# A change to a kernel

A Trainium2 kernel in raw Bass. Each change is traced through the code before it is run; then its result is given, and at the end why.

## The inputs

From the reference program:

~~~python
kernel_name = 'mk_adj_ffn_d2_adj_r2_9cb751'
~~~

The reference program's inputs, by name, type and shape:

~~~text
x: float32 [4096, 128]
adj: int32 [4096, 4096]
L0_gnn_W: float32 [128, 128]
L0_gnn_a: float32 [256, 1]
L0_ffn_weight: float32 [128, 128]
L0_ffn_bias: float32 [128]
L1_gnn_W: float32 [128, 128]
L1_gnn_a: float32 [256, 1]
L1_ffn_Wg: float32 [128, 8]
L1_ffn_bg: float32 [8]
L1_ffn_bias: float32 [8]
L1_ffn_W1: float32 [8, 128, 256]
L1_ffn_b1: float32 [8, 256]
L1_ffn_W2: float32 [8, 256, 128]
L1_ffn_b2: float32 [8, 128]
~~~

## The kernel

This version passes the check below. Parts that the changes do not touch are left out, as marked.

~~~python
from contextlib import ExitStack
from dataclasses import dataclass
from typing import Callable
import numpy as np
import concourse.bass as bass
from concourse import mybir
F32 = mybir.dt.float32
F16 = mybir.dt.float16
F8 = mybir.dt.float8e4
U8 = mybir.dt.uint8
U16 = mybir.dt.uint16
U32 = mybir.dt.uint32
# ... lines 13 to 16 left out
N = 4096
P = 128
F = 128
TILES = N // P
GROUPS = 4
SUB = 4
PANELS = TILES // SUB
PW = SUB * P
LAST_PANEL = range(TILES - SUB, TILES)
# ... lines 26 to 32 left out
V_SCALE = 256.0
LOW = 2048.0
# ... lines 35 to 45 left out
PART_GROUPS = tuple((n + SUB - 1) // SUB for n in PART_TILES)
# ... lines 47 to 51 left out
SLOT_GROUPS = sum(PART_GROUPS)
# ... lines 53 to 55 left out
@dataclass
class Experts:
    sync: Callable
    gpsimd: Callable
    tensor: Callable
    scalar: Callable
# ... lines 62 to 67 stand in the diff
    adj_g = adj.rearrange("(b c q s) (g k) -> c s g q b k", b=GROUPS, c=PANELS, q=32, s=SUB, g=GROUPS)
    with ExitStack() as ctx:
        def sb(name, shape, dt):
            return ctx.enter_context(nc.sbuf_tensor(name, shape, dt))
        def wait_alone(eng, semaphore, value):
            eng.wait_ge(semaphore, value)
# ... lines 74 to 84 stand in the diff
        prep_w = nc.dram_tensor("prep_w", [P, 2 * F + 2], F32)
        xs = nc.dram_tensor("xs", [sum(PART_ROWS), ROW], F16)
        ys = nc.dram_tensor("ys", [2 * N + SLOT_TILES * P, F], F32)
        mask = sb("mask", [P, PANELS, PANELS, PW * SUB], U8)
        X = sb("X", [P, TILES, F], F32)
        V = [sb(f"V{m}", [P, TILES, VCOLS], F16) for m in range(2)]
        val1 = V[1][:].rearrange("p t c -> p (t c)").bitcast(F32).rearrange("p (t c) -> p t c", t=TILES)
        val = val1[:, :, 0:F]
        s1_row = sb("s1_row", [P, 2, PW], F32)
        ident = sb("ident", [P, P], F32)
        S12 = sb("S12", [P, 2, TILES], F32)
# ... lines 96 to 98 left out
        AC = sb("AC", [P, 2, TILES], F32)
        BD = sb("BD", [P, 2, TILES], F32)
# ... lines 101 to 113 left out
        turned = sb("turned", [P, PANELS, P], U32)
        work = sb("work", [P, 20640], U8)
# ... lines 116 to 120 left out
        def carve(buf):
            o = [0]
            def take(shape, dt=F32, size=4):
                r = at(buf, o[0], shape, dt, size)
                o[0] += int(np.prod(shape)) * size
                return r
            return take
        PS = ctx.enter_context(nc.psum_tensor("PS", [P, 8, 512], F32))
# ... lines 129 to 135 left out
        next_loaded = sem("next_loaded")
# ... lines 137 to 160 left out
        rows_loaded = [sem(f"row_loaded{k}") for k in range(2)]
        rows_out = sem("rows_out")
        all_gates = [sem(f"gates{k}") for k in range(2)]
        all_gates_last = [sem(f"gates_last{k}") for k in range(2)]
        def gate(w, j, subs):
            for s in subs:
                last = nc.vector.tensor_scalar(gate8[j % 2][:, :, s], s1_row[:, w % 2, :],
                                               neg_s2[:, SUB * j + s:SUB * j + s + 1], float(ONE_BYTE),
                                               ALU.is_gt, ALU.mult)
            return last
        def act_gate(w, j, subs=(SUB - 1,)):
            for s in subs:
                last = nc.scalar.activation(gate8[j % 2][:, :, s], s1_row[:, w % 2, :], ACT.Relu, scale=BIG,
                                            bias=s2_big[:, SUB * j + s:SUB * j + s + 1])
# ... lines 175 to 182 stand in the diff
                ins.then_inc(chain, 1)
                dve.wait_ge(chain, n[0])
            nc.vector.tensor_tensor(mean[:, t], stats[:, t, 1], stats[:, t, 4], ALU.add)
            nc.vector.tensor_tensor(tmp[:, 1, t], stats[:, t, 2], stats[:, t, 5], ALU.add)
            link(nc.vector.tensor_tensor(tmp[:, 0, t], stats[:, t, 1], stats[:, t, 4], ALU.subtract))
            nc.vector.tensor_scalar(mean[:, t], mean[:, t], 0.5, None, ALU.mult)
            link(nc.vector.tensor_tensor(tmp[:, 0, t], tmp[:, 0, t], tmp[:, 0, t], ALU.mult))
            link(nc.vector.scalar_tensor_tensor(tmp[:, 0, t], tmp[:, 0, t], F / 4.0, tmp[:, 1, t], ALU.mult, ALU.add))
            nc.vector.tensor_scalar(tmp[:, 0, t], tmp[:, 0, t], 1.0 / F, EPS, ALU.mult, ALU.add).then_inc(var_ready, 1)
            if between:
                between()
            dve.wait_ge(root_ready, 1)
            link(nc.vector.reciprocal(rstd[:, t], tmp[:, 2, t]))
            link(nc.vector.tensor_tensor(tmp[:, 3, t], rstd[:, t], rstd[:, t], ALU.mult))
            link(nc.vector.tensor_tensor(tmp[:, 3, t], tmp[:, 3, t], tmp[:, 0, t], ALU.mult))
            link(nc.vector.tensor_scalar(tmp[:, 3, t], tmp[:, 3, t], -0.5, 1.5, ALU.mult, ALU.add))
            link(nc.vector.tensor_tensor(rstd[:, t], rstd[:, t], tmp[:, 3, t], ALU.mult))
# ... lines 200 to 202 left out
        def flat(buf):
            return buf.rearrange("p a b -> p (a b)")
        def linker(eng, semaphore):
            n = [0]
            def link(ins):
                n[0] += 1
# ... lines 209 to 217 stand in the diff
        b2_rows = take_raw([F])
        b2_p = take_raw([F], F16, 2)
        Wg_p = [take_raw([E], F16, 2) for _ in range(2)]
# ... lines 221 to 226 left out
        home8 = take_raw([TILES])
# ... lines 228 to 230 left out
        iota_m = take_raw([FIRST * SUB])
        order8 = take_raw([E, E])
# ... lines 233 to 238 stand in the diff
        mask_flat = mask[:].rearrange("p a b c -> p (a b c)")
        panel_bytes = PANELS * PW * SUB
        take_route = carve(mask_flat[:, 0:panel_bytes])
        take_weights = carve(mask_flat[:, panel_bytes:3 * panel_bytes])
        take = carve(mask_flat[:, 3 * panel_bytes:])
# ... lines 244 to 246 left out
        logits = take_route([TILES, E])
        top8 = take_route([TILES, 8])
# ... lines 249 to 451 left out
        def pad_experts(sp, part):
            sp.wait_ge(ends_ready, part + 1)
            _, rows = nc.values_load_multi_w_load_instructions(
# ... lines 455 to 491 left out
        def tile_ends(dve, part, link):
# ... lines 493 to 503 left out
            link(nc.vector.tensor_scalar(keep_f[:, cols], left_f[:, cols], lane, None, ALU.is_gt))
# ... lines 505 to 519 stand in the diff
            W_sum = take([2, 3])
# ... lines 521 to 523 left out
            W_ext = (W_back[:, 0, :], W1_ext)[layer]
# ... lines 525 to 570 stand in the diff
                b = 2 + 2 * (q % 2)
# ... lines 572 to 574 left out
            @block.sync
            def _(sp):
                if layer == 0:
                    half = PANELS // 2
                    def load_x(h):
                        for g in range(GROUPS):
                            xv = X[32 * g:32 * g + 32].rearrange("p (c s) f -> p c (s f)", s=SUB)
                            sp.dma_start(xv[:, half * h:half * h + half], x_g[g][:, half * h:half * h + half])\
                                .then_inc(x_loaded[h], 16)
                    load_x(0)
                    sp.dma_start(W_in[:, 0, :], W0).then_inc(loaded, 16)
                    sp.dma_start(W_in[:, 1, :], W1).then_inc(loaded, 16)
# ... lines 587 to 599 left out
            def _(pool):
                if layer == 0:
                    nc.gpsimd.memset(val1[:, :, F], 1.0)
                    nc.gpsimd.memset(ident[:], 0.0).then_inc(ident_ready, 1)
                    pool.wait_ge(ident_ready, 1)
                    nc.gpsimd.affine_select(out=ident[:], in_=ident[:], compare_op=ALU.not_equal, fill=1.0,
                                            base=0, pattern=[[-1, P]], channel_multiplier=1).then_inc(ident_ready, 1)
                    for h in range(2):
                        pool.wait_ge(x_loaded[h], 16 * GROUPS)
                        load_adj(pool, 0, h)
                    for c in range(PANELS):
                        pool.wait_ge(mr_ready, 1 + c // SUB)
                        t = SUB * c
                        nc.gpsimd.tensor_scalar(val[:, t, :], X[:, t, :], mean[:, t:t + 1], rstd[:, t:t + 1],
                                                ALU.subtract, ALU.mult).then_inc(val_in_pool, 1)
                        if c in (1, 3, 5):
# ... lines 616 to 622 stand in the diff
                            pool.wait_ge(stats_read, 1)
                        nc.gpsimd.tensor_tensor(tiles(c), tiles(c), bias_row.rearrange("p (o f) -> p o f", o=1)
                                                .to_broadcast((P, SUB, F)), ALU.add).then_inc(bias_in, 1)
            @block.tensor
            def _(pe):
                if layer == 0:
                    pe.wait_ge(ident_ready, 2)
                    pe.wait_ge(loaded, 16 * 5)
                    nc.tensor.transpose(PS[:, 6, 0:P], W_in[:, 0, :], ident[:])
                    nc.tensor.transpose(PS[:, 6, P:2 * P], W_in[:, 1, :], ident[:]).then_inc(weights_T, 1)
                    pe.wait_ge(centred, 1)
# ... lines 634 to 638 left out
                    last.then_inc(centred_T, 1)
                def to_T(q):
                    k, c = chunks[q]
                    if layer == 0 and c % (PANELS // 2) == 0:
# ... lines 643 to 648 stand in the diff
                        last = nc.tensor.transpose(bank_T(q)[:, s * P:s * P + P], X[:, SUB * c + s, :], ident[:])
                    last.then_inc(turned_done, 1)
                to_T(0)
                if layer == 0:
                    pe.wait_ge(prepared, 1)
                for q, (k, c) in enumerate(chunks):
# ... lines 655 to 660 stand in the diff
                            pe.wait_ge(s12_in, c2 + 1)
                        pe.wait_ge(val_in if k2 else x_added, c2 + 1)
# ... lines 663 to 666 left out
                    last.then_inc(prod_done, 1)
                pe.wait_ge(pmax, 1)
# ... lines 669 to 674 stand in the diff
                                            ident[:], start=True, stop=True)
                last.then_inc(row0_done, 1)
            def outs(act, q):
                c = chunks[q][1]
                act.wait_ge(prod_done, q + 1)
                nc.scalar.copy(S12[:, :, SUB * c:SUB * c + SUB].rearrange("p k s -> p s k"),
                               products(q)[:, :, F:F + 2]).then_inc(s12_in, 1)
                if layer == 1:
# ... lines 683 to 689 stand in the diff
            def normalise_last(act, c):
                act.wait_ge(mr_ready, 1 + c // SUB)
# ... lines 692 to 694 left out
                last.then_inc(val_in_act, 1)
            @block.scalar
            def _(act):
                if layer == 0:
                    act.wait_ge(ident_ready, 2)
                    nc.scalar.activation(spare[:, 0:1], ident[:, 0:1], ACT.Sqrt)
                    act.wait_ge(weights_T, 1)
                    nc.scalar.copy(W_T[:, 0:2, :].rearrange("p k f -> p (k f)"), PS[:, 6, 0:2 * P])\
                        .then_inc(weights_in, 1)
                    act.wait_ge(centred_T, 1)
                    nc.scalar.copy(W_back[:, :, 0:F], PS[:, 7, 0:2 * P].rearrange("p (k f) -> p k f", k=2))
                    nc.scalar.copy(Wf_back, PS[:, 7, 2 * P:3 * P])
# ... lines 707 to 721 stand in the diff
                        if c == 1:
# ... lines 723 to 727 left out
                        if c == 2:
                            root(act, 1)
# ... lines 730 to 735 left out
                act.wait_ge(args_ready, 1)
                nc.scalar.activation(BD[:, 0, :], warg[:, 2, :], ACT.Exp).then_inc(exps_ready, 1)
# ... lines 738 to 748 stand in the diff
                    q = step[0, c]
                    if layer == 0:
                        normalise(val[:, SUB * c + 1, :], SUB * c + 1).then_inc(val_in, 1)
                        dve.wait_ge(val_in_pool, c + 1)
                    dve.wait_ge(prod_done, q + 1)
                    if layer == 1:
                        dve.wait_ge(bias_in, c + 1)
                    else:
                        dve.wait_ge(s12_in, c + 1)
                        dve.wait_ge(val_in, c + 1)
                        dve.wait_ge(val_in_act, c + 1)
# ... lines 760 to 763 left out
                    last.then_inc(x_added, 1)
                def statistics(tiles):
                    for t in tiles:
                        last = nc.vector.bn_stats(stats[:, t, :], X[:, t, :])
                    return last
                if layer == 0:
                    dve.wait_ge(x_loaded[0], 16 * GROUPS)
                    statistics(range(TILES // 2)).then_inc(stats_read, 1)
                    dve.wait_ge(loaded, 16 * 5)
                    dve.wait_ge(weights_in, 1)
                    nc.vector.tensor_reduce(W_sum[:, 0, :], W_T, AX.X, ALU.add).then_inc(summed_w, 1)
                    dve.wait_ge(summed_w, 1)
                    nc.vector.tensor_scalar(W_sum[:, 1, :], W_sum[:, 0, :], 1.0 / F, None, ALU.mult)\
                        .then_inc(summed_w, 1)
                    dve.wait_ge(summed_w, 2)
                    nc.vector.tensor_tensor(W_c, W_T, W_sum[:, 1, :].rearrange("p (k o) -> p k o", o=1)
                                            .to_broadcast((P, 3, F)), ALU.subtract).then_inc(centred, 1)
                    def second_half():
                        dve.wait_ge(x_loaded[1], 16 * GROUPS)
                        statistics(range(TILES // 2, TILES)).then_inc(stats_read, 1)
# ... lines 784 to 790 stand in the diff
                    turn(dve, 0, 0)
                    add(0)
                    factors_of(1, lambda: add(1))
                    for c in range(2, PANELS - 1):
                        if c % 2 == 0:
# ... lines 796 to 813 stand in the diff
                                        .to_broadcast((P, 2, TILES)), ALU.mult).then_inc(s12_scaled, 1)
                dve.wait_ge(s12_scaled, 1)
                nc.vector.tensor_reduce(smax[:, 0:1], S12[:, 1, :], AX.X, ALU.max).then_inc(pmax, 1)
                nc.vector.tensor_scalar(neg_s2[:], S12[:, 1, :], -1.0, None, ALU.mult)
                nc.vector.tensor_scalar(s2_big[:], S12[:, 1, :], BIG, None, ALU.mult).then_inc(neg_ready, 1)
                dve.wait_ge(max_done, 1)
                nc.vector.tensor_reduce(smax[:, 1:2], PS[:, 0, 0:P], AX.X, ALU.max).then_inc(allmax, 1)
                dve.wait_ge(neg_ready, 1)
                dve.wait_ge(allmax, 1)
                nc.vector.tensor_scalar(warg[:, 2, :], S12[:, 1, :], smax[:, 1:2], None, ALU.subtract)
                nc.vector.tensor_scalar(warg[:, 0, :], S12[:, 0, :], smax[:, 1:2], 1.0 - alpha,
                                        ALU.add, ALU.mult).then_inc(warg0, 1)
                dve.wait_ge(warg0, 1)
                nc.vector.tensor_scalar(warg[:, 1, :], warg[:, 0, :], -1.0, 0.0, ALU.mult, ALU.min).then_inc(warg0, 1)
                dve.wait_ge(warg0, 2)
# ... lines 829 to 874 stand in the diff
                        body(w)
# ... lines 876 to 882 stand in the diff
                    sp.wait_ge(row_loaded, 16 * w)
                    sp.wait_ge(gates, PANELS * (w - 1))
                    sp.wait_ge(gates_last, PANELS * (w - 1))
                    sp.dma_start(s1_row[:, w % 2, :], row(layer, w)).then_inc(row_loaded, 16)
                    if layer == 1 and w == 4:
                        by_row = We1.rearrange("e d h -> d e h")
                        sp.wait_ge(masks_ready, PANELS * 3)
                        sp.dma_start(W1_in, by_row).then_inc(W1_loaded, 16)
                        sp.dma_start(W1_last, by_row[LAST_F:F].to_broadcast((P, E, HID))).then_inc(W1_loaded, 16)
                    if layer == 1 and w == 5:
                        sp.wait_ge(W1_less, SUB)
                        sp.dma_start(W1_in[LAST_F:F], be1.rearrange("(o e) h -> o e h", o=1)).then_inc(W1_loaded, 16)
                        for h in range(2):
                            sp.dma_start(W2_in.rearrange("p (e b) f -> p e b f", e=E)[:, 4 * h:4 * h + 4],
                                         We2.rearrange("e (b p) f -> p e b f", b=HB)[:, 4 * h:4 * h + 4])\
                                .then_inc(W2_loaded, 16)
# ... lines 899 to 937 left out
            def finish_last(dve, blocks):
                w = PANELS - 1
                if blocks.start == 0:
                    dve.wait_ge(summed_used, w + 1)
                for ib in blocks:
                    dve.wait_ge(acc_out, 4 * w + 4 + ib + 1)
                    nc.vector.tensor_tensor(summed[:, ib, :], scaled[ib % 2][:, 0, :], scaled[ib % 2][:, 1, :],
                                            ALU.add).then_inc(scaled_used, 1)
                    dve.wait_ge(scaled_used, 4 * w + 2 + ib + 1)
                    last_link(nc.vector.scalar_tensor_tensor(summed[:, ib, 0:F + 1], summed[:, ib, F + 1:VCOLS], 1.0 / LOW,
                                                             summed[:, ib, 0:F + 1], ALU.mult, ALU.add))
                    last_link(nc.vector.reciprocal(rden[:, ib:ib + 1], summed[:, ib, F:F + 1]))
                    t = X[:, w * SUB + ib, :]
                    last = nc.vector.scalar_tensor_tensor(t, summed[:, ib, 0:F], rden[:, ib:ib + 1], t,
                                                          ALU.mult, ALU.add)
                return last
# ... lines 954 to 1035 left out
            def after_masks(dve, w, j):
# ... lines 1037 to 1058 left out
                elif j == 6 and w == 1:
                    dve.wait_ge(const_loaded, 16 * 6)
                    route_link(nc.vector.tensor_tensor(Wg_in, Wg_in, gate_row, ALU.subtract))
                    nc.vector.tensor_tensor(Wg_in, Wg_in, gate_bias, ALU.add).then_inc(gate_sum, 1)
                elif j == 7 and w == 1:
                    dve.wait_ge(const_high, 2)
                    nc.vector.scalar_tensor_tensor(Wg_p[1], Wg_in, SW, Wg_p[0], ALU.mult, ALU.subtract)
                    nc.vector.scalar_tensor_tensor(b2_p[32:32 + E, :], b2_rows[32:32 + E, :], SH * SW / HOT,
                                                   b2_p[32:32 + E, :], ALU.mult, ALU.subtract).then_inc(const_low, 1)
# ... lines 1068 to 1071 left out
                table_steps = tile_table(0, table_link)
            @block.vector
# ... lines 1074 to 1085 stand in the diff
            def _(pe):
                pe.sem_inc(masks_used, 2)
                def pe_panel(w):
                    for j in range(PANELS):
                        pe.wait_ge(v_low, 2 * j + 2)
# ... lines 1091 to 1093 left out
                        wait_alone(pe, masks_ready, PANELS * w + j + 1)
# ... lines 1095 to 1168 left out
            def high_parts(act, c):
                for m in range(2):
                    act.wait_ge(product_ready, 2 * c + 1 + m)
                    nc.scalar.mul(V[m][:, SUB * c:SUB * c + SUB, 0:F + 1], product[c % 2][m], 1.0 / LOW)\
                        .then_inc(v_high, 1)
# ... lines 1174 to 1183 left out
            def constants(pool):
# ... lines 1185 to 1209 left out
                counted(home8, [[16, TILES]], by_row=16 * TILES)
                counted(lane, [[0, 1]], by_row=1)
                counted(spill, [[P, SLOT_TILES]], base=2 * N, by_row=1)
                counted(iota_t, [[1, PART_TILES[0]]])
                counted(iota_m, [[P, FIRST * SUB]])
# ... lines 1215 to 1222 stand in the diff
                        high_parts(act, c + 1)
                    if c == 0:
                        high_parts(act, 1)
# ... lines 1226 to 1230 left out
                act.wait_ge(v_low, 2 * PANELS)
                end_panel(act, 0, True)
                if layer == 0:
# ... lines 1234 to 1240 left out
                        gate_last(act, w, 7, False)
                        end_panel(act, w, True)
# ... lines 1243 to 1248 stand in the diff
                        if w >= 2:
                            logits_out(act, w - 2, PS[:, 1, 0:SUB * E])
# ... lines 1251 to 1258 left out
                        if w == 1:
                            act.wait_ge(gate_sum, 1)
                            nc.scalar.mul(Wg_p[0], Wg_in, SW).then_inc(const_high, 1)
                            nc.scalar.mul(b2_p, b2_rows, SH * SW / HOT).then_inc(const_high, 1)
                        split_part(act, w, 3)
                        end_panel(act, w, w < PANELS - 1)
                    experts.scalar(act)
# ... lines 1266 to 1272 stand in the diff
                        if ib == 0:
                            pool.wait_ge(summed_used, w + 1)
                        nc.gpsimd.tensor_tensor(summed[:, ib, :], scaled[ib % 2][:, 0, :], scaled[ib % 2][:, 1, :],
                                                ALU.add).then_inc(scaled_used, 1)
# ... lines 1277 to 1280 left out
                            load_adj(pool, 1 + n // 4, n % 4, range(2 * (k % 2), 2 * (k % 2) + 2))
# ... lines 1282 to 1287 stand in the diff
                        load_adj(pool, w + 2, 0)
# ... lines 1289 to 1293 left out
                else:
                    constants(pool)
                    for w in range(1, PANELS):
                        add(w - 1)
                        if w >= 3:
                            send(pool, w - 3)
# ... lines 1300 to 1305 stand in the diff
            take_work = carve(work)
            half_y = SLOT_GROUPS // 2
            ysb = [take([half_y, SUB, F]), take_work([half_y, SUB, F])]
            take_row = carve(s1_row[:].rearrange("p a b -> p (a b)").bitcast(U8))
            xT = [take_row([2, PW], F16, 2) for _ in range(2)]
            yk = [carve(v[:].rearrange("p t c -> p (t c)").bitcast(U8))([PANELS // 2, 2 * SUB * F]) for v in V]
            wts = take([4, TILES])
            code_i = take([SLOT_TILES], I32)
# ... lines 1314 to 1344 stand in the diff
            def y_bank(u):
                return 7 if u >= 8 and u % 2 else 5
            def wait_y_read(pe, u):
                before = [k for k in range(u) if y_bank(k) == y_bank(u)]
                if before and UNITS[before[-1]] >= 0:
                    pe.wait_ge(y_in, UNITS[before[-1]] + 1)
                elif before:
                    pe.wait_ge(yd_in, -UNITS[before[-1]])
# ... lines 1353 to 1356 left out
            def store(eng, c, groups=range(GROUPS)):
                xv = X[:].rearrange("p (c s) f -> p c (s f)", s=SUB)
                for g in groups:
                    eng.dma_start(out_g[g][:, c, :], xv[32 * g:32 * g + 32, c, :]).then_inc(stored, 16)
# ... lines 1361 to 1365 left out
            def sync(sp):
                def load_rows(part):
                    base = GROUPS_FIRST * part
                    for g in range(base, base + PART_GROUPS[part]):
                        _, rows = nc.values_load_multi_w_load_instructions(
# ... lines 1371 to 1503 left out
            def turned(act, g):
# ... lines 1505 to 1562 left out
            def vector(dve, finish_last):
# ... lines 1564 to 1667 left out
                dve.wait_ge(yd_in, E)
                nc.vector.sem_inc(x_last, 1)
                combine(PART_PANELS[1][0], last_ready)
                c = PART_PANELS[1][1]
                t = slice(SUB * c, SUB * c + SUB)
                for k in range(2):
                    y = yk[c // SUB][:, c % SUB].rearrange("p (s k f) -> p k s f", s=SUB, k=2)[:, k]
                    dve.wait_ge(y_weighted, k + 1)
                    last = nc.vector.tensor_tensor(X[:, t, :], X[:, t, :], y, ALU.add)
                    if k == 0:
# ... lines 1678 to 1689 stand in the diff
    import numpy as _np
# ... lines 1691 to 1695 left out
    for name in _INS:
        a = _np.ascontiguousarray(inputs[name])
        arrays[f"in_{name}"] = a
        args.append(nc.dram_tensor(f"in_{name}", a.shape, _mybir.dt.from_np(a.dtype), kind="ExternalInput").ap())
    args.append(nc.dram_tensor("out_x", (4096, 128), _mybir.dt.float32, kind="ExternalOutput").ap())
# ... lines 1701 to 1703 left out
~~~

## The check

Each version is built for the chip and then run in the instruction-level simulator with its race detector on. The run must end, and the outputs must be finite and agree with the reference within bounds. A version can fail by a data race, a semaphore race, a deadlock, NaN or inf, wrong values, a read of memory that it has not written, or a refusal by the build. The simulator fills memory that was never written with NaN and refuses most reads of bytes that still belong to an earlier tile. The race detector takes semaphore waits and drains, with what follows from them, as order. Queue order serves between TensorE's matmuls and transposes, except in the row-tile case below; on another engine it does not order a compute instruction's write after an earlier compute instruction's read, whatever the distance. It also counts as data races, when nothing orders them, two engines on one PSUM bank and 32-partition quadrant, reads included; two matmuls from different row tiles of one tiling mode into one bank and quadrant; and two Pool instructions in which different Q7 cores both read or both write the same 16 partitions, the cores being counted from each operand's start partition. A wait on an engine's compute instruction covers its earlier compute instructions. Most reads of SBUF or PSUM bytes last written under another tensor's name are refused, padding included.

## Change 1, to the kernel above

~~~diff
--- before.py
+++ after.py
@@ -62,6 +62,17 @@
     vector: Callable
     turned: Callable
     first_rows: Callable
+@dataclass
+class Node:
+    warg: object
+    s1_T: object
+    exps_ready: object
+    s1T_in: object
+@dataclass
+class Before:
+    acc_out: object
+    summed_used: object
+    m1_ready: object
 def gnn_moe_kernel(nc, x, adj, W0, a0, Wf, bf, W1, a1, Wg, bg, gbias, We1, be1, We2, be2, out):
     x_g = x.rearrange("(g c q s) f -> g q c (s f)", g=GROUPS, c=PANELS, q=32, s=SUB)
     out_g = out.rearrange("(g c q s) f -> g q c (s f)", g=GROUPS, c=PANELS, q=32, s=SUB)
@@ -74,11 +85,11 @@
             eng.sem_inc(passed[str(eng.engine)], 1)
         def sem(name):
             return ctx.enter_context(nc.semaphore(name))
-        def stage_sem(name):
-            handle = ctx2.enter_context(nc.semaphore(name))
-            assert handle not in spent, name
-            of_stage.append(handle)
+        def early_sem(name):
+            handle = early.enter_context(nc.semaphore(name))
+            spent.append(handle)
             return handle
+        early, spent = ExitStack(), []
         passed = {str(e.engine): sem(f"passed_{n}")
                   for n, e in (("pe", nc.tensor), ("act", nc.scalar), ("dve", nc.vector), ("pool", nc.gpsimd))}
         s1_rows = nc.dram_tensor("s1_rows", [2, TILES, P], F32)
@@ -175,8 +186,7 @@
             return last
         def row(layer, w):
             return s1_rows[layer, bass.ds(w * SUB, SUB), :].rearrange("(o s) p -> o (s p)", o=1).to_broadcast((P, PW))
-        def norm_stats(dve, tag, tmp, root_ready, var_ready, t=slice(0, TILES), between=None):
-            chain = stage_sem(tag + "_stats_chain")
+        def norm_stats(dve, chain, tmp, root_ready, var_ready, t=slice(0, TILES), between=None):
             n = [0]
             def link(ins):
                 n[0] += 1
@@ -209,9 +219,6 @@
                 ins.then_inc(semaphore, 1)
                 eng.wait_ge(semaphore, n[0])
             return link
-        def clear_spent(pool):
-            for handle in spent:
-                pool.sem_clear(handle)
         Wg_in = take_raw([E])
         gate_row = take_raw([E])
         gate_bias = take_raw([E])
@@ -233,6 +240,11 @@
         expert_row = take_raw([1])
         zeros = take_raw([ROW], F16, 2)
         eps1 = take_raw([1])
+        take_norm = carve(turned[:].bitcast(U8).rearrange("p a b -> p (a b)"))
+        norm_tmp = [take_norm([4, TILES]) for _ in range(2)]
+        norm_tiles = (slice(0, LAST_PANEL.start), slice(LAST_PANEL.start, TILES), slice(0, TILES))
+        norm_var = [sem(f"n1_var_ready{k}") for k in range(3)]
+        norm_root_in = [sem(f"n1_root_ready{k}") for k in range(3)]
         take_turned = carve(turned[:].bitcast(U8).rearrange("p a b -> p (a b)"))
         xn32 = take_turned([SUB, F])
         xTf = take_turned([2, SUB, P], F16, 2)
@@ -505,15 +517,17 @@
             nc.vector.tensor_scalar(keep_i[:, cols].bitcast(I32), keep_f[:, cols], -1.0, None, ALU.mult)
             link(nc.vector.scalar_tensor_tensor(spill_i[:, cols], keep_f[:, cols], 0.0, spill[:, cols],
                                                 ALU.is_equal, ALU.mult))
-        def node_stage(layer):
+        def node_stage(layer, before):
+            node_sem = early_sem if layer == 0 else sem
             L = f"n{layer}_"
             take = carve(work)
             x_T = [take([PW]) for _ in range(2)]
-            tmp = [take([4, TILES]) for _ in range(1 + layer)]
-            warg = take([3, TILES])
+            take_small = take_norm if layer else take
+            tmp = norm_tmp if layer else [take([4, TILES])]
             s1_T = s1_row[:, 1, 0:P]
+            warg = s1_row[:, 1, P:P + 3 * TILES].rearrange("p (k t) -> p k t", k=3)
             neg_mr = take([TILES])
-            spare = take([2])
+            spare = take_small([2])
             W_in = take([2, F])
             a_cols = take([2, 2])
             W_T = take([3, F])
@@ -525,46 +539,48 @@
             VF = VF1
             alpha = ALPHAS[layer]
             if layer == 0:
-                x_loaded = [stage_sem(f"{L}x_loaded{h}") for h in range(2)]
-                loaded = stage_sem(L + "loaded")
-                ident_ready = stage_sem(L + "ident_ready")
-                weights_T = stage_sem(L + "weights_T")
-                weights_in = stage_sem(L + "weights_in")
-                summed_w = stage_sem(L + "summed_w")
-                centred = stage_sem(L + "centred")
-                centred_T = stage_sem(L + "centred_T")
-                prepared = stage_sem(L + "prepared")
-                kept = stage_sem(L + "kept")
-                mr_ready = stage_sem(L + "mr_ready")
-                val_in_act = stage_sem(L + "val_in_act")
-                val_in_pool = stage_sem(L + "val_in_pool")
-            var_ready = [stage_sem(f"{L}var_ready{k}") for k in range(2)]
-            root_ready = [stage_sem(f"{L}root_ready{k}") for k in range(2)]
-            turned_done = stage_sem(L + "turned_done")
-            turned_in = stage_sem(L + "turned_in")
-            prod_done = stage_sem(L + "prod_done")
-            x_added = stage_sem(L + "x_added")
-            s12_in = stage_sem(L + "s12_in")
-            val_in = stage_sem(L + "val_in")
-            stats_read = stage_sem(L + "stats_read")
-            bias_in = stage_sem(L + "bias_in") if layer else None
-            s12_scaled = stage_sem(L + "s12_scaled")
-            pmax = stage_sem(L + "pmax")
-            allmax = stage_sem(L + "allmax")
-            warg0 = stage_sem(L + "warg0")
-            args_ready = stage_sem(L + "args_ready")
-            exps_ready = stage_sem(L + "exps_ready")
-            factors_ready = stage_sem(L + "factors_ready") if layer else None
-            neg_ready = stage_sem(L + "neg_ready")
-            max_done = stage_sem(L + "max_done")
-            s1T_in = stage_sem(L + "s1T_in")
-            row0_done = stage_sem(L + "row0_done")
+                x_loaded = [node_sem(f"{L}x_loaded{h}") for h in range(2)]
+                loaded = node_sem(L + "loaded")
+                ident_ready = node_sem(L + "ident_ready")
+                weights_T = node_sem(L + "weights_T")
+                weights_in = node_sem(L + "weights_in")
+                summed_w = node_sem(L + "summed_w")
+                centred = node_sem(L + "centred")
+                centred_T = node_sem(L + "centred_T")
+                prepared = node_sem(L + "prepared")
+                kept = node_sem(L + "kept")
+                mr_ready = node_sem(L + "mr_ready")
+                val_in_act = node_sem(L + "val_in_act")
+                val_in_pool = node_sem(L + "val_in_pool")
+            if layer == 0:
+                var_ready = [node_sem(f"{L}var_ready{k}") for k in range(2)]
+                root_ready = [node_sem(f"{L}root_ready{k}") for k in range(2)]
+            else:
+                var_ready, root_ready = norm_var, norm_root_in
+            turned_done = node_sem(L + "turned_done")
+            turned_in = node_sem(L + "turned_in")
+            prod_done = node_sem(L + "prod_done")
+            x_added = node_sem(L + "x_added")
+            s12_in = node_sem(L + "s12_in")
+            val_in = node_sem(L + "val_in")
+            stats_read = node_sem(L + "stats_read")
+            bias_in = node_sem(L + "bias_in") if layer else None
+            s12_scaled = node_sem(L + "s12_scaled")
+            pmax = node_sem(L + "pmax")
+            allmax = node_sem(L + "allmax")
+            warg0 = node_sem(L + "warg0")
+            args_ready = node_sem(L + "args_ready")
+            exps_ready = sem(L + "exps_ready")
+            factors_ready = node_sem(L + "factors_ready")
+            neg_ready = node_sem(L + "neg_ready")
+            max_done = node_sem(L + "max_done")
+            s1T_in = sem(L + "s1T_in")
+            row0_done = node_sem(L + "row0_done")
             halves = (slice(0, TILES // 2), slice(TILES // 2, TILES))
             ahead = 3
             chunks = [(k, c - k * ahead) for c in range(PANELS + layer * ahead) for k in range(1 + layer)
                       if 0 <= c - k * ahead < PANELS]
             step = {kc: q for q, kc in enumerate(chunks)}
-            block = ctx2.enter_context(nc.Block(no_gpsimd_drain=True))
             def bank_T(q):
                 return PS[:, q % 2, :]
             def products(q):
@@ -616,7 +632,7 @@
                             load_adj(pool, (c + 3) // 8, (c + 3) // 2 % 4)
                     load_adj(pool, 1, 1)
                 else:
-                    clear_spent(pool)
+                    pool.wait_ge(next_loaded, 16 * 3)
                     for c in range(PANELS):
                         pool.wait_ge(turned_done, step[0, c] + 1)
                         if c == PANELS - 1:
@@ -643,6 +659,10 @@
                         pe.wait_ge(x_loaded[c // (PANELS // 2)], 16 * GROUPS)
                     if k:
                         pe.wait_ge(x_added, c + 1)
+                    elif layer == 1:
+                        pe.wait_ge(before.summed_used, PANELS + c // (PANELS - 1))
+                    if layer == 1 and q == 0:
+                        pe.wait_ge(before.acc_out, 4 * PANELS + 1)
                     if q >= 2:
                         pe.wait_ge(turned_in, q - 1)
                     for s in range(SUB):
@@ -655,6 +675,9 @@
                     if q + 1 < len(chunks):
                         to_T(q + 1)
                     pe.wait_ge(turned_in, q + 1)
+                    if layer == 1 and q == 0:
+                        pe.wait_ge(next_loaded, 16 * 3)
+                        pe.wait_ge(before.acc_out, 4 * PANELS + 3)
                     if q >= 2:
                         k2, c2 = chunks[q - 2]
                         if k2 == layer:
@@ -669,6 +692,8 @@
                 nc.tensor.matmul(PS[:, 0, 0:P], smax[:, 0:1].to_broadcast((P, P)), ident[:], start=True, stop=True)\
                     .then_inc(max_done, 1)
                 pe.wait_ge(s12_scaled, 1)
+                if layer == 1:
+                    pe.wait_ge(before.acc_out, 4 * PANELS + 4)
                 nc.tensor.transpose(PS[0:TILES, 6, 0:P], S12[:, 0, :], ident[:])
                 for s in range(SUB):
                     last = nc.tensor.matmul(PS[:, 7, s * P:s * P + P], S12[:, 0, s:s + 1].to_broadcast((P, P)),
@@ -683,7 +708,7 @@
                     nc.scalar.copy(val[:, SUB * c:SUB * c + SUB, :], products(q)[:, :, 0:F]).then_inc(val_in, 1)
             def root(act, k):
                 act.wait_ge(var_ready[k], 1)
-                buf, t = (tmp[k], slice(0, TILES)) if layer else (tmp[0], halves[k])
+                buf, t = (tmp[k // 2], norm_tiles[k]) if layer else (tmp[0], halves[k])
                 nc.scalar.activation(buf[:, 2, t], buf[:, 0, t], ACT.Sqrt).then_inc(root_ready[k], 1)
             def exp_table():
                 nc.scalar.activation(spare[:, 1:2], ident[:, 0:1], ACT.Exp)
@@ -707,15 +732,17 @@
                     nc.scalar.copy(W_back[:, :, F:F + 2], PS[:, 6, 0:4].rearrange("p (k f) -> p k f", k=2))\
                         .then_inc(prepared, 1)
                     root(act, 0)
+                else:
+                    act.wait_ge(before.m1_ready, PANELS * PANELS)
                 for q, (k, c) in enumerate(chunks):
-                    if layer == 1 and q == 1:
-                        root(act, 0)
+                    if layer == 1 and (k, c) == (0, PANELS - 2):
+                        root(act, 1)
                     act.wait_ge(turned_done, q + 1)
                     if q >= 2:
                         act.wait_ge(prod_done, q - 1)
                     nc.scalar.copy(x_T[q % 2], bank_T(q)).then_inc(turned_in, 1)
                     if layer == 1 and q == len(chunks) - 1:
-                        root(act, 1)
+                        root(act, 2)
                     if q and chunks[q - 1][0] == layer:
                         outs(act, q - 1)
                     if layer == 0:
@@ -738,11 +765,9 @@
                 nc.scalar.activation(BD[:, 1, :], warg[:, 2, :], ACT.Exp, scale=alpha).then_inc(exps_ready, 1)
                 act.wait_ge(row0_done, 1)
                 nc.scalar.copy(s1_row[:, 0, :], PS[:, 7, :]).then_inc(rows_loaded[layer], 16)
-                nc.scalar.activation(AC[:], warg[:, 0:2, :], ACT.Exp).then_inc(exps_ready, 1)
-                nc.scalar.copy(s1_T[0:TILES, :], PS[0:TILES, 6, 0:P]).then_inc(s1T_in, 1)
                 act.wait_ge(neg_ready, 1)
                 act.wait_ge(rows_loaded[layer], 16)
-                act_gate(0, 0, (2, 3)).then_inc(all_gates_last[layer], 1)
+                act_gate(0, 0, (2,))
             @block.vector
             def _(dve):
                 def add(c):
@@ -784,7 +809,7 @@
                     def factors_of(h, between):
                         t = halves[h]
                         dve.wait_ge(stats_read, h + 1)
-                        norm_stats(dve, f"{L}{h}", tmp[0], root_ready[h], var_ready[h], t, between)
+                        norm_stats(dve, node_sem(f"{L}{h}_stats_chain"), tmp[0], root_ready[h], var_ready[h], t, between)
                         nc.vector.scalar_tensor_tensor(neg_mr[:, t], mean[:, t], -1.0, rstd[:, t], ALU.mult, ALU.mult)\
                             .then_inc(mr_ready, 1)
                     factors_of(0, second_half)
@@ -796,18 +821,24 @@
                             turn(dve, 0, c // 2)
                         add(c)
                 else:
-                    last = statistics(LAST_PANEL)
-                    last.then_inc(stats_read, 1)
-                    dve.wait_ge(stats_read, 1)
-                    norm_stats(dve, f"{L}0", tmp[0], root_ready[0], var_ready[0])
-                    for c in range(PANELS):
+                    def add_and_read(c):
                         add(c)
                         dve.wait_ge(x_added, c + 1)
-                        last = statistics(range(SUB * c, SUB * c + SUB))
+                        return statistics(range(SUB * c, SUB * c + SUB))
+                    for c in range(PANELS):
+                        if c == PANELS - 4:
+                            dve.wait_ge(before.summed_used, PANELS + 1)
+                            statistics(LAST_PANEL).then_inc(stats_read, 1)
+                        if c == PANELS - 3:
+                            dve.wait_ge(stats_read, 1)
+                            norm_stats(dve, node_sem(f"{L}1_stats_chain"), tmp[0], root_ready[1], var_ready[1], norm_tiles[1],
+                                       lambda: add_and_read(PANELS - 3))
+                        else:
+                            last = add_and_read(c)
                 if layer == 1:
                     last.then_inc(stats_read, 1)
                     dve.wait_ge(stats_read, 2)
-                    norm_stats(dve, f"{L}1", tmp[1], root_ready[1], var_ready[1])
+                    norm_stats(dve, node_sem(f"{L}2_stats_chain"), tmp[1], root_ready[2], var_ready[2])
                     nc.vector.tensor_tensor(val1[:, :, F], tmp[1][:, 0, :], rstd[:], ALU.mult)
                 dve.wait_ge(s12_in, PANELS)
                 nc.vector.tensor_tensor(S12[:], S12[:], rstd[:].rearrange("p (o t) -> p o t", o=1)
@@ -829,46 +860,47 @@
                 nc.vector.tensor_scalar(warg[:, 0, :], warg[:, 0, :], 0.0, None, ALU.min).then_inc(args_ready, 1)
                 if layer == 0:
                     add(PANELS - 1)
+                    dve.wait_ge(kept, 16 * 2)
                 dve.wait_ge(exps_ready, 2)
                 if layer == 1:
                     nc.vector.scalar_tensor_tensor(VF, BD[:], V_SCALE * LOW, rstd[:].rearrange("p (o t) -> p o t", o=1)
                                                    .to_broadcast((P, 2, TILES)), ALU.mult, ALU.mult)\
                         .then_inc(factors_ready, 1)
-                    dve.wait_ge(factors_ready, 1)
-                nc.vector.tensor_scalar(BD[:], BD[:], V_SCALE * LOW, None, ALU.mult)
-                dve.wait_ge(rows_loaded[layer], 16)
-                gate(0, 0, (0, 1)).then_inc(all_gates[layer], 1)
-        def attention_stage(layer):
+                else:
+                    nc.vector.tensor_scalar(BD[:], BD[:], V_SCALE * LOW, None, ALU.mult).then_inc(factors_ready, 1)
+                dve.wait_ge(factors_ready, 1)
+            return Node(warg, s1_T, exps_ready, s1T_in)
+        def attention_stage(layer, node):
             L = f"a{layer}_"
             row_loaded = rows_loaded[layer]
-            product_ready = stage_sem(L + "product_ready")
-            v_high = stage_sem(L + "v_high")
-            v_low = stage_sem(L + "v_low")
+            product_ready = sem(L + "product_ready")
+            v_high = sem(L + "v_high")
+            v_low = sem(L + "v_low")
             gates, gates_last = all_gates[layer], all_gates_last[layer]
-            m1_ready = stage_sem(L + "m1_ready")
-            masks_ready = stage_sem(L + "masks_ready")
-            masks_used = stage_sem(L + "masks_used")
-            acc_done = stage_sem(L + "acc_done")
-            acc_out = stage_sem(L + "acc_out")
-            scaled_used = stage_sem(L + "scaled_used")
-            lows_added = stage_sem(L + "lows_added")
-            rden_ready = stage_sem(L + "rden_ready")
-            summed_used = stage_sem(L + "summed_used")
-            last_chain = stage_sem(L + "last_chain")
+            m1_ready = sem(L + "m1_ready")
+            masks_ready = sem(L + "masks_ready")
+            masks_used = sem(L + "masks_used")
+            acc_done = sem(L + "acc_done")
+            acc_out = sem(L + "acc_out")
+            scaled_used = sem(L + "scaled_used")
+            lows_added = sem(L + "lows_added")
+            rden_ready = sem(L + "rden_ready")
+            summed_used = sem(L + "summed_used")
+            last_chain = sem(L + "last_chain")
             if layer == 1:
-                const_loaded = stage_sem(L + "const_loaded")
-                const_high = stage_sem(L + "const_high")
-                const_low = stage_sem(L + "const_low")
-                consts_chain = stage_sem(L + "consts_chain")
-                W1_loaded = stage_sem(L + "W1_loaded")
-                W2_loaded = stage_sem(L + "W2_loaded")
-                experts_high = stage_sem(L + "experts_high")
-                table_chain = [stage_sem(f"{L}table_chain{k}") for k in range(2)]
-                W1_less = stage_sem(L + "W1_less")
-                weights_low = stage_sem(L + "weights_low")
+                const_loaded = sem(L + "const_loaded")
+                const_high = sem(L + "const_high")
+                const_low = sem(L + "const_low")
+                consts_chain = sem(L + "consts_chain")
+                W1_loaded = sem(L + "W1_loaded")
+                W2_loaded = sem(L + "W2_loaded")
+                experts_high = sem(L + "experts_high")
+                table_chain = [sem(f"{L}table_chain{k}") for k in range(2)]
+                W1_less = sem(L + "W1_less")
+                weights_low = sem(L + "weights_low")
                 table_link = linker(nc.vector, table_chain[0])
                 experts = moe_stage(acc_out, weights_low, table_chain, table_link)
-                gate_sum = stage_sem(L + "gate_sum")
+                gate_sum = sem(L + "gate_sum")
             def over(eng, a, b, body):
                 if layer == 0:
                     with eng.Fori(a, b) as w:
@@ -876,7 +908,6 @@
                 else:
                     for w in range(a, b):
                         body(w)
-            block = ctx2.enter_context(nc.Block(no_gpsimd_drain=True))
             @block.sync
             def _(sp):
                 def next_row(w):
@@ -1074,12 +1105,16 @@
             def _(dve):
                 dve.sem_inc(summed_used, 1)
                 products(dve, 0)
+                dve.wait_ge(row_loaded, 16)
+                gate(0, 0, (0, 1)).then_inc(gates, 1)
                 low_part(dve, 0)
                 panel(dve, 0, True, False)
                 over(dve, 1, PANELS - 1, lambda w: panel(dve, w, False, False))
                 panel(dve, PANELS - 1, False, True)
                 if layer == 0:
-                    finish_last(dve, range(SUB))
+                    dve.wait_ge(masks_ready, PANELS * PANELS)
+                    norm_stats(dve, sem("n1_0_stats_chain"), norm_tmp[0], norm_root_in[0], norm_var[0], norm_tiles[0])
+                    finish_last(dve, range(SUB)).then_inc(summed_used, 1)
                 else:
                     experts.vector(dve, finish_last)
             @block.tensor
@@ -1215,8 +1250,12 @@
                 counted(order8, [[1, E], [-1, E]]).then_inc(const_ready, 1)
             @block.scalar
             def _(act):
+                high_parts(act, 0)
+                act_gate(0, 0, (3,)).then_inc(gates_last, 1)
+                nc.scalar.activation(AC[:], node.warg[:, 0:2, :], ACT.Exp).then_inc(node.exps_ready, 1)
+                nc.scalar.copy(node.s1_T[0:TILES, :], PS[0:TILES, 6, 0:P]).then_inc(node.s1T_in, 1)
+                act.wait_ge(node.s1T_in, 1)
                 act.sem_inc(acc_out, 4)
-                high_parts(act, 0)
                 gate_last(act, 0, 1, True)
                 for c in range(PANELS):
                     if 0 < c < PANELS - 1:
@@ -1243,6 +1282,9 @@
                     for j in range(SUB, PANELS):
                         gate_last(act, PANELS - 1, j, False)
                     nc.scalar.activation(smax[:, 0:1], ident[:, 0:1], ACT.Sqrt)
+                    act.wait_ge(norm_var[0], 1)
+                    nc.scalar.activation(norm_tmp[0][:, 2, norm_tiles[0]], norm_tmp[0][:, 0, norm_tiles[0]], ACT.Sqrt)\
+                        .then_inc(norm_root_in[0], 1)
                     end_panel(act, PANELS - 1, False)
                 else:
                     for w in range(1, PANELS):
@@ -1266,7 +1308,6 @@
             @block.gpsimd
             def _(pool):
                 pool.sem_inc(scaled_used, 2)
-                clear_spent(pool)
                 def add(w):
                     for ib in range(SUB):
                         pool.wait_ge(acc_out, 4 * w + 4 + ib + 1)
@@ -1282,6 +1323,8 @@
                 pool.wait_ge(v_low, 2 * PANELS)
                 if layer == 0:
                     add(0)
+                    for handle in spent:
+                        pool.sem_clear(handle)
                     with pool.Fori(1, PANELS - 2) as w:
                         load_adj(pool, w + 1, 2)
                         load_adj(pool, w + 1, 3)
@@ -1300,6 +1343,7 @@
                         norm_factors(pool, w - 1)
                         low_parts(nc.gpsimd, w - 1)
                     experts.gpsimd(pool)
+            return Before(acc_out, summed_used, m1_ready)
         def moe_stage(acc_out, weights_low, table_chain, table_link):
             L = "m_"
             hid = [take([2, HB, PW], F16, 2) for _ in range(2)]
@@ -1314,31 +1358,31 @@
             first_f = take([SLOT_TILES])
             differs = take([SLOT_TILES], I32)
             ids = take([2, SLOT_TILES], I32)
-            xs_in = [stage_sem(f"{L}xs_in{g}") for g in range(SLOT_GROUPS)]
-            T_done = stage_sem(L + "T_done")
-            T_in = stage_sem(L + "T_in")
-            h_done = stage_sem(L + "h_done")
-            h_high = stage_sem(L + "h_high")
-            h_low = stage_sem(L + "h_low")
-            y_done = stage_sem(L + "y_done")
-            y_in = stage_sem(L + "y_in")
-            chain = stage_sem(L + "chain")
-            ids_ready = stage_sem(L + "ids_ready")
-            y_sent = [stage_sem(f"{L}y_sent{k}") for k in range(2)]
-            y_back = [stage_sem(f"{L}y_back{c}") for c in range(PANELS)]
-            w_arg = stage_sem(L + "w_arg")
-            w_exp = stage_sem(L + "w_exp")
-            x_ready = stage_sem(L + "x_ready")
-            last_ready = stage_sem(L + "last_ready")
-            y_weighted = stage_sem(L + "y_weighted")
-            stored = stage_sem(L + "stored")
+            xs_in = [sem(f"{L}xs_in{g}") for g in range(SLOT_GROUPS)]
+            T_done = sem(L + "T_done")
+            T_in = sem(L + "T_in")
+            h_done = sem(L + "h_done")
+            h_high = sem(L + "h_high")
+            h_low = sem(L + "h_low")
+            y_done = sem(L + "y_done")
+            y_in = sem(L + "y_in")
+            chain = sem(L + "chain")
+            ids_ready = sem(L + "ids_ready")
+            y_sent = [sem(f"{L}y_sent{k}") for k in range(2)]
+            y_back = [sem(f"{L}y_back{c}") for c in range(PANELS)]
+            w_arg = sem(L + "w_arg")
+            w_exp = sem(L + "w_exp")
+            x_ready = sem(L + "x_ready")
+            last_ready = sem(L + "last_ready")
+            y_weighted = sem(L + "y_weighted")
+            stored = sem(L + "stored")
             at_cols = [None] * SLOT_GROUPS
             hot8 = take([E], F16, 2)
             share = take([2, SUB, E])
             comb = take([SUB, E])
-            share_ready = stage_sem(L + "share_ready")
-            x_last = stage_sem(L + "x_last")
-            yd_in = stage_sem(L + "yd_in")
+            share_ready = sem(L + "share_ready")
+            x_last = sem(L + "x_last")
+            yd_in = sem(L + "yd_in")
             place_of = {n: u for u, n in enumerate(UNITS)}
             def part_of(g):
                 return int(g >= GROUPS_FIRST)
@@ -1678,12 +1722,10 @@
                         link(last)
                 last.then_inc(last_ready, 1)
             return Experts(sync, gpsimd, tensor, scalar, vector, turned, first_rows)
-        spent, of_stage = [], []
-        for stage in (lambda: node_stage(0), lambda: attention_stage(0), lambda: node_stage(1),
-                      lambda: attention_stage(1)):
-            with ExitStack() as ctx2:
-                spent, of_stage = of_stage, []
-                stage()
+        with nc.Block(no_gpsimd_drain=True) as block:
+            first = attention_stage(0, node_stage(0, None))
+            early.close()
+            attention_stage(1, node_stage(1, first))
 _INS = ['x', 'adj', 'L0_gnn_W', 'L0_gnn_a', 'L0_ffn_weight', 'L0_ffn_bias', 'L1_gnn_W', 'L1_gnn_a', 'L1_ffn_Wg',
         'L1_ffn_bg', 'L1_ffn_bias', 'L1_ffn_W1', 'L1_ffn_b1', 'L1_ffn_W2', 'L1_ffn_b2']
 def kernel(**inputs):
~~~

### Trace

1. Diff, in order.
   - Dataclasses `Node` and `Before` are added.
   - `stage_sem` becomes `early_sem`, whose handles go in `spent`.
   - `norm_stats` takes its chain semaphore as an argument, and `clear_spent` goes.
   - `norm_tmp`, `norm_tiles`, `norm_var` and `norm_root_in` appear; `norm_tmp` lies in `turned`.
   - `warg` moves to `s1_row[:, 1, 128:224]`, and layer 1's `spare` moves to `turned`.
   - Layer 1's node code gains waits on `before.acc_out`, `before.summed_used`, `before.m1_ready` and `next_loaded`.
   - The Sqrt roots are split in three.
   - The `AC` exp, the `s1_T` copy and part of the first gate move into attention.
   - Pool clears `spent` after `add(0)` in attention 0.
   - One Block replaces four, so the barriers between stages go.

2. Space. `turned` is 8*128*4 = 4096 bytes. `norm_tmp` takes 2*4*32*4 = 1024 and `spare` takes 8. `warg` takes 3*32 = 96 columns after column 128, and 224 is below 512. `work` loses bytes. All of it fits.

3. Can the first panel of attention 0 overwrite PSUM that the node still needs? ScalarE now reads `PS[0:TILES, 6, 0:P]` after `act_gate(0, 0, (3,)).then_inc(gates_last, 1)`. The copy increments `s1T_in`, then `act.wait_ge(node.s1T_in, 1)` stands before `act.sem_inc(acc_out, 4)`. A bare increment would prove only dispatch, so the wait matters. TensorE's accumulator wait is left out, but the initial credit of 4 fits the counts 4w+4+ib+1. DVE's reads of bank 0 and of the products come before its `factors_ready` wait, whose count reaches ScalarE through `product_ready`.

4. Does row 1 overwrite `warg` before the `AC` exp reads it? `s1_row[:, 1, :]` is the target of the `sp.dma_start` that loads row 1. Its source `s1_rows` comes from `s1_T`. ScalarE issues the `AC` exp before the copy that increments `s1T_in`, and a wait on that copy covers earlier ScalarE instructions. SP's store lines are left out; the row data itself depends on that count, so the DMA follows the read.

5. Can the moved ScalarE work deadlock? DVE waits `exps_ready` 2, which the two `BD` exps supply; the `AC` exp makes 3. `high_parts(act, 0)` waits on `product_ready`, which `products(dve, 0)` gives before DVE's gate. DVE's gate waits for `row_loaded` 16, incremented in the node code. `gates_last` comes next. No cycle.

6. The clear. Pool executes `pool.sem_clear(handle)` after `v_low` 16 and acc_out 5..8. Could an old wait or increment be outstanding?
   - DVE's last early wait is `factors_ready`, before `products`.
   - ScalarE's are `row0_done` and `neg_ready`, before `high_parts`.
   - TensorE's is `s12_scaled`, before `row0_done`.
   - The DMA counts `x_loaded` and `loaded` are awaited in full, and `dve.wait_ge(kept, 16 * 2)` now covers the stores.
   - `exps_ready` and `s1T_in` were made with plain `sem`, so they are not cleared.
   - SP's waits in the omitted node lines cannot be checked.

7. Could a reused number be incremented before the clear? `early.close()` lets layer 1 take the numbers. TensorE's first layer 1 increment follows `summed_used` 8 and acc_out 33. Those need Pool's sums of later panels, issued after the clear. The other engines follow `turned_done`, or DVE's `before.summed_used` 9. Ordered.

8. Counts of `summed_used`: credit 1, plus one per panel 0..6 by the wait `w + 1`, gives 8. `finish_last(...).then_inc(summed_used, 1)` gives 9. TensorE waits for 8 + c//7, that is 8 for c=0..6 and 9 for c=7. DVE waits for 9 before the last panel's statistics.

9. PSUM between layers. `acc_out` ends at 4+32 = 36. At 33 block 0 is out, and transposes use banks 0 and 1. At 35 blocks 0..2 are out, before products use banks 2..5. At 36 banks 6 and 7 are used. Two banks per block fit eight banks, though the accumulator mapping is left out.

10. The root in attention 0. DVE waits `masks_ready` 64, which its panel 7 finishes, then issues `norm_stats` for tiles 0..27. This makes `turned` free for `norm_tmp`. ScalarE has finished the last gates, waits `norm_var[0]`, takes Sqrt and goes to `end_panel`. DVE needs `acc_out` 33 only in `finish_last`. No cycle. The tile 24..27 statistics are in omitted lines; the old layer 1 node code made only `LAST_PANEL` statistics before its first `norm_stats`, so they were already made in attention.

11. Pool adds the bias to X in layer 1: do DVE's statistics of panel 6 still read those bytes? Pool waits `turned_done`; TensorE waits acc_out 33; ScalarE reaches that only after `norm_var[0]`. That is a DVE increment issued after those statistics. The path is closed. For panel 7 the `stats_read` wait closes it.

12. The node 1 schedule. Chunks run (0,0),(0,1),(0,2),(0,3),(1,0),(0,4),(1,1),(0,5),(1,2),(0,6). `root(act, 1)` stands before q=9 and waits `var_ready[1]`. DVE gives it at c=5, after add(4), which needs prod_done 6. Then `between` adds panel 5 and needs prod_done 8; TensorE product 7 needs turned_in 8, which ScalarE gave at q=7. `to_T(8)` needs x_added 3. Nothing waits on q=9. The third root waits after the last copy, and DVE's final adds need only products that earlier copies permit.

13. Values. add(0..6) find `rstd` for tiles 0..27 from attention 0; add(7) follows the tile 28..31 factors. At c=5 `last` is not set, but c=6 and c=7 set it, so `stats_read` 2 covers all statistics. `tmp[k // 2]` gives `norm_tmp[0]` for roots 0 and 1 and `norm_tmp[1]` for root 2, matching DVE. The moved `AC` write in layer 1 comes after ScalarE's old reads by way of acc_out 36.

14. `x_T` in `work` is written after `turned_done`, hence after acc_out 33 and all mask reads for that block. `before.m1_ready` 64 adds the gate reads. `W1_ext` and `bias_row` are guarded by `next_loaded` 48 on TensorE and Pool. Layout against the omitted loader cannot be compared.

15. Semaphores now live longer. The visible lists total under the 256 on the core, of which some are reserved, with the group count unknown.

16. The forecast is a pass. The riskiest access is the reuse of PSUM and semaphores across the removed barriers. It is closed by `pe.wait_ge(before.acc_out, ...)`, by `act.wait_ge(node.s1T_in, 1)` and by the clear placed before the Pool work that layer 1 depends on. What risk remains lies in omitted lines, most likely a data or semaphore race.

Verdict before the run: it passes the check (chance of passing: 73 in 100).

### Result

The version passed the check. It also gave the right result on a Trainium2 chip.

## Why change 1 passed

A near version failed with a data race:

~~~text
RaceCondition: Single-core race (core 0)
WRITE(work) without proper synchronization with prior op READ(work) which is Activation instruction #52, but this WRITE is only synchronized with Activation instructions through #51.
Prior Instruction I-1440 : ACT Activation out=[dt.float32@AC_set:[[64, 128], [1, 64]]] in=[dt.float32@work_set+1152:[[5160, 128], [1, 64]], 0, 1, 0] func=ActivationFunctionType.Exp  update:S[n0_exps_ready]++1
[cut]
~~~

From that version to this one:

~~~diff
--- before.py
+++ after.py
@@ -525,6 +525,6 @@
             take_small = take_norm if layer else take
             tmp = norm_tmp if layer else [take([4, TILES])]
-            warg = take_small([3, TILES])
             s1_T = s1_row[:, 1, 0:P]
+            warg = s1_row[:, 1, P:P + 3 * TILES].rearrange("p (k t) -> p k t", k=3)
             neg_mr = take([TILES])
             spare = take_small([2])
@@ -861,4 +861,5 @@
                 if layer == 0:
                     add(PANELS - 1)
+                    dve.wait_ge(kept, 16 * 2)
                 dve.wait_ge(exps_ready, 2)
                 if layer == 1:
@@ -1254,4 +1255,5 @@
                 nc.scalar.activation(AC[:], node.warg[:, 0:2, :], ACT.Exp).then_inc(node.exps_ready, 1)
                 nc.scalar.copy(node.s1_T[0:TILES, :], PS[0:TILES, 6, 0:P]).then_inc(node.s1T_in, 1)
+                act.wait_ge(node.s1T_in, 1)
                 act.sem_inc(acc_out, 4)
                 gate_last(act, 0, 1, True)
~~~

The move that could most easily have broken is the delayed read of `warg`. `nc.scalar.activation(AC[:], node.warg[:, 0:2, :], ACT.Exp)` now runs inside attention 0, with no block boundary before it. Any engine that reuses the bytes of `warg` must therefore be ordered after this instruction, as by a wait on it or on a later compute instruction of ScalarE.

In the near version layer 0's `warg` was carved from `work`. The message shows that Exp, #52, reading `work_set+1152`. The offset fits: `x_T` takes 2 × 512 floats and `tmp` takes 4 × 32, together 1152. A later write to `work` was ordered only through ScalarE #51, so nothing held it behind #52. The writer is not named; likely it is attention 0's own use of `work`, released by an earlier ScalarE increment.

The passing version sets `warg = s1_row[:, 1, P:P + 3 * TILES]`. Nothing in `work` can then overtake the read. The next writer of `warg`'s bytes there is the row DMA at w=1. Its source comes from `s1_T`, whose copy is issued after the Exp and increments `s1T_in`, and a wait on that copy covers the Exp. The wait on SP's side is in left-out lines, so this last link is likely rather than printed.

The rule comes from the check and the message: a wait covers an engine's instructions only up to the one waited on.

The trace in hindsight. The forecast was right. Step 4 decided it: it followed the delayed Exp to the next writer of its bytes and closed it through `s1T_in`. Step 2 recorded that `warg` moved but only for its space; that its old place in `work` would race was not noticed.

Steps 3, 4, 6, 9, 10, 14 and 15 rested on left-out lines: the accumulator mapping, SP's store, SP's early waits, the tile 24 to 27 statistics, the loader layout and the semaphore total. The simulator pass settles that these hold for the checker, and the correct chip result agrees for the run made.

To carry over. When a read is moved past a removed block boundary, list every later writer of its source bytes and check that each is ordered after that read, as by a wait on it or on a later compute instruction of the same engine, not only after the one just before it.
